# Fourth layer's tap sum reduced over columns on the Vector and Pool engines before three matmuls, first filter strip normalised in two parts, and one stage barrier folded away

A Trainium2 kernel in raw Bass, reviewed for correctness before it was run.

## The reference

~~~python
import numpy as np
import jax
import jax.numpy as jnp
def _softmax(x, axis=-1):
    return jax.nn.softmax(x, axis=axis)
def _gelu(x):
    return jax.nn.gelu(x, approximate=True)
def _silu(x):
    return jax.nn.silu(x)
def _sigmoid(x):
    return jax.nn.sigmoid(x)
def _layernorm(x, axis=-1, eps=1e-05):
    m = jnp.mean(x, axis=axis, keepdims=True)
    v = jnp.var(x, axis=axis, keepdims=True)
    return (x - m) / jnp.sqrt(v + eps)
def _scatter_add(tgt, idx, src, axis=0):
    return tgt.at[idx].add(src)
def _segment_sum(src, seg, n):
    return jax.ops.segment_sum(src, seg, n)
kernel_name = 'mk_conv_preact_d4_conv_nhwc64_r2_331e58'
def setup_inputs(seed: int=0):
    np.random.seed(seed)
    _w = jnp.asarray
    def _rec_inputs():
        import jax
        import jax.numpy as jnp
        _gk = jax.random.key(seed)
        x = -0.000125 + 0.9999 * jax.random.normal(jax.random.fold_in(_gk, 1), (8, 128, 128, 32), jnp.float32)
        return x
    x = _rec_inputs()
    def _L0_conv_setup():
        import jax, jax.numpy as jnp
        import numpy as np
        DIM, MULTI = (32, 4)
        B, H, W = (8, 128, 128)
        def _gelu(t):
            return jax.nn.gelu(t, approximate=False)
        key = jax.random.key(seed)
        k0, k1, k2, k3 = jax.random.split(key, 4)
        x = jax.random.normal(k0, (B, H, W, DIM), dtype=jnp.float32)
        w1 = jax.random.normal(k1, (DIM, MULTI), dtype=jnp.float32)
        wg = jax.random.normal(k2, (MULTI, DIM, DIM), dtype=jnp.float32) / np.float32(np.sqrt(DIM))
        w2 = jax.random.normal(k3, (DIM, MULTI), dtype=jnp.float32) / np.float32(np.sqrt(MULTI))
        return {'x': x, 'w1': w1, 'wg': wg, 'w2': w2}
    _L0_conv_all = _L0_conv_setup()
    _L0_conv_in = {k: v for k, v in _L0_conv_all.items() if k in ('w1', 'wg', 'w2')}
    del _L0_conv_all
    def _L1_conv_setup():
        import jax, jax.numpy as jnp
        import numpy as np
        from jax import lax
        def make_fir_kernel():
            k1 = np.array([1.0, 3.0, 3.0, 1.0], np.float32)
            k2 = np.outer(k1, k1)
            k2 /= np.sum(np.abs(k2))
            return k2.astype(np.float32)
        key = jax.random.key(seed)
        x = jax.random.normal(key, (16, 128, 128, 32), dtype=jnp.float32)
        kernel = jnp.asarray(make_fir_kernel())
        return {'x': x, 'kernel': kernel}
    _L1_conv_all = _L1_conv_setup()
    _L1_conv_in = {k: v for k, v in _L1_conv_all.items() if k in ('kernel',)}
    del _L1_conv_all
    def _L2_conv_setup():
        import jax, jax.numpy as jnp
        import numpy as np
        DIM = 32
        OUT_DIM = 32
        HEADS = 4
        WS = 8
        N = WS * WS
        QK_OUT = N * HEADS + OUT_DIM
        key = jax.random.key(seed)
        k1, k2, k3 = jax.random.split(key, 3)
        x = jax.random.normal(k1, (8, 128, 128, DIM), dtype=jnp.float32)
        W_qk = jax.random.normal(k2, (QK_OUT, DIM), dtype=jnp.float32) * (1.0 / np.sqrt(DIM))
        b_qk = jax.random.normal(k3, (QK_OUT,), dtype=jnp.float32) * 0.01
        temperature = jnp.full((HEADS,), 1.0 / np.sqrt(DIM), dtype=jnp.float32)
        return {'x': x, 'W_qk': W_qk, 'b_qk': b_qk, 'temperature': temperature}
    _L2_conv_all = _L2_conv_setup()
    _L2_conv_in = {k: v for k, v in _L2_conv_all.items() if k in ('W_qk', 'b_qk', 'temperature')}
    del _L2_conv_all
    def _L3_conv_setup():
        import jax, jax.numpy as jnp
        import numpy as np
        BN_EPS = 0.001
        LEAKY_ALPHA = 0.3
        K = 3
        S = 1
        key = jax.random.key(seed)
        k1, k2 = jax.random.split(key)
        B, H, W, C = (16, 64, 64, 32)
        inputs = jax.random.normal(k1, (B, H, W, C), dtype=jnp.float32)
        W1 = jax.random.normal(k2, (C, K * K), dtype=jnp.float32) * (1.0 / np.sqrt(C))
        b1 = jnp.zeros((K * K,), dtype=jnp.float32)
        gamma = jnp.ones((C,), dtype=jnp.float32)
        beta = jnp.zeros((C,), dtype=jnp.float32)
        return {'inputs': inputs, 'W1': W1, 'b1': b1, 'gamma': gamma, 'beta': beta}
    _L3_conv_all = _L3_conv_setup()
    _L3_conv_in = {k: v for k, v in _L3_conv_all.items() if k in ('W1', 'b1', 'gamma', 'beta')}
    del _L3_conv_all
    return {'x': x, 'L0_conv_w1': _L0_conv_in['w1'], 'L0_conv_wg': _L0_conv_in['wg'], 'L0_conv_w2': _L0_conv_in['w2'], 'L1_conv_kernel': _L1_conv_in['kernel'], 'L2_conv_W_qk': _L2_conv_in['W_qk'], 'L2_conv_b_qk': _L2_conv_in['b_qk'], 'L2_conv_temperature': _L2_conv_in['temperature'], 'L3_conv_W1': _L3_conv_in['W1'], 'L3_conv_b1': _L3_conv_in['b1'], 'L3_conv_gamma': _L3_conv_in['gamma'], 'L3_conv_beta': _L3_conv_in['beta']}
def reference(x, L0_conv_w1, L0_conv_wg, L0_conv_w2, L1_conv_kernel, L2_conv_W_qk, L2_conv_b_qk, L2_conv_temperature, L3_conv_W1, L3_conv_b1, L3_conv_gamma, L3_conv_beta):
    import jax
    import jax.numpy as jnp
    def _L0_conv_ref(x, w1, wg, w2):
        import jax, jax.numpy as jnp
        import numpy as np
        DIM, MULTI = (32, 4)
        B, H, W = (8, 128, 128)
        def _gelu(t):
            return jax.nn.gelu(t, approximate=False)
        y = _gelu(x[..., :, None] * w1)
        z = _gelu(jnp.einsum('bhwim,moi->bhwmo', y, wg))
        out = jnp.einsum('bhwmc,cm->bhwc', z, w2)
        return out
    def _L1_conv_ref(x, kernel):
        import jax, jax.numpy as jnp
        import numpy as np
        from jax import lax
        def make_fir_kernel():
            k1 = np.array([1.0, 3.0, 3.0, 1.0], np.float32)
            k2 = np.outer(k1, k1)
            k2 /= np.sum(np.abs(k2))
            return k2.astype(np.float32)
        C = x.shape[-1]
        xp = jnp.pad(x, ((0, 0), (1, 2), (1, 2), (0, 0)))
        w = jnp.tile(kernel[:, :, None, None], (1, 1, 1, C))
        out = lax.conv_general_dilated(xp, w, window_strides=(1, 1), padding='VALID', dimension_numbers=('NHWC', 'HWIO', 'NHWC'), feature_group_count=C)
        return out
    def _L2_conv_ref(x, W_qk, b_qk, temperature):
        import jax, jax.numpy as jnp
        import numpy as np
        DIM = 32
        OUT_DIM = 32
        HEADS = 4
        WS = 8
        N = WS * WS
        QK_OUT = N * HEADS + OUT_DIM
        B, H, W, _ = x.shape
        qk = jnp.einsum('bhwc,oc->bhwo', x, W_qk) + b_qk
        pad_h = -H % WS
        pad_w = -W % WS
        qk = jnp.pad(qk, ((0, 0), (0, pad_h), (0, pad_w), (0, 0)))
        Hp, Wp = (H + pad_h, W + pad_w)
        H1, W1 = (Hp // WS, Wp // WS)
        ck = OUT_DIM // HEADS
        q = qk[..., :N * HEADS]
        k = qk[..., N * HEADS:]
        q = q.reshape(B, WS, H1, WS, W1, HEADS, N)
        q = q.transpose(0, 2, 4, 5, 6, 1, 3).reshape(B, H1, W1, HEADS, N, WS * WS)
        k = k.reshape(B, WS, H1, WS, W1, HEADS, ck)
        k = k.transpose(0, 2, 4, 5, 6, 1, 3).reshape(B, H1, W1, HEADS, ck, WS * WS)
        attn = jnp.einsum('bxyhcp,bxyhdp->bxyhcd', q, k)
        attn = attn * temperature[None, None, None, :, None, None]
        out = attn.reshape(B, H1, W1, HEADS, WS, WS, ck)
        out = out.transpose(0, 3, 6, 1, 4, 2, 5).reshape(B, HEADS * ck, H1 * WS, W1 * WS)
        out = out[:, :, :H, :W]
        return out.transpose(0, 2, 3, 1)
    def _L3_conv_ref(inputs, W1, b1, gamma, beta):
        import jax, jax.numpy as jnp
        import numpy as np
        BN_EPS = 0.001
        LEAKY_ALPHA = 0.3
        K = 3
        S = 1
        B, H, W, C = inputs.shape
        nH = (H - K) // S + 1
        nW = (W - K) // S + 1
        ci = jnp.arange(nH) * S + K // 2
        cj = jnp.arange(nW) * S + K // 2
        centers = inputs[:, ci][:, :, cj]
        kernel = centers @ W1 + b1
        kernel = kernel.reshape(B, nH, nW, K, K, 1)
        hi = jnp.arange(nH)[:, None] * S + jnp.arange(K)[None, :]
        wi = jnp.arange(nW)[:, None] * S + jnp.arange(K)[None, :]
        patches = inputs[:, hi]
        patches = patches[:, :, :, wi]
        patches = patches.transpose(0, 1, 3, 2, 4, 5)
        weighted = patches * kernel
        yout = jnp.zeros_like(inputs).at[:, hi[:, None, :, None], wi[None, :, None, :], :].add(weighted)
        mean = jnp.mean(yout, axis=(0, 1, 2))
        var = jnp.var(yout, axis=(0, 1, 2))
        yn = (yout - mean) * jax.lax.rsqrt(var + BN_EPS) * gamma + beta
        return jnp.where(yn >= 0, yn, LEAKY_ALPHA * yn)
    def _gn(v, G=32, eps=1e-05):
        B_, H_, W_, C_ = v.shape
        g = v.reshape(B_, H_, W_, G, C_ // G)
        m = jnp.mean(g, axis=(1, 2, 4), keepdims=True)
        s = jnp.var(g, axis=(1, 2, 4), keepdims=True)
        return ((g - m) / jnp.sqrt(s + eps)).reshape(v.shape)
    def _ln_c(v, eps=1e-06):
        m = jnp.mean(v, axis=-1, keepdims=True)
        s = jnp.var(v, axis=-1, keepdims=True)
        return (v - m) / jnp.sqrt(s + eps)
    def _ln_t(v, eps=1e-05):
        m = jnp.mean(v, axis=-1, keepdims=True)
        s = jnp.var(v, axis=-1, keepdims=True)
        return (v - m) / jnp.sqrt(s + eps)
    def _to_tokens(v):
        B_, H_, W_, C_ = v.shape
        return v.reshape(B_, H_ * W_, C_)
    def _from_tokens(t, like):
        return t.reshape(like.shape)
    x = x + _L0_conv_ref(_gn(x), L0_conv_w1, L0_conv_wg, L0_conv_w2)
    x = x + _L1_conv_ref(_gn(x), L1_conv_kernel)
    x = x + _L2_conv_ref(_gn(x), L2_conv_W_qk, L2_conv_b_qk, L2_conv_temperature)
    x = x + _L3_conv_ref(_gn(x), L3_conv_W1, L3_conv_b1, L3_conv_gamma, L3_conv_beta)
    return x
_drawn_inputs = setup_inputs
def setup_inputs(seed=0):
    import zlib
    import numpy as np
    out = dict(_drawn_inputs(seed))
    spreads = {'L2_conv_temperature': (0.1767766922712326, 0.2),
     'L3_conv_b1': (0.0, 0.8),
     'L3_conv_gamma': (1.0, 0.2),
     'L3_conv_beta': (0.0, 0.1)}
    factors = {'L2_conv_b_qk': 7.649}
    for name, (base, spread) in spreads.items():
        noise = np.random.default_rng([zlib.crc32(name.encode()), seed]).standard_normal(out[name].shape)
        drawn = base * np.exp(spread * noise) if base else spread * noise
        out[name] = jnp.asarray(drawn.astype(out[name].dtype))
    for name, factor in factors.items():
        out[name] = (out[name] * factor).astype(out[name].dtype)
    return out
~~~

## The kernel before

This version passed the check below.

Parts that the change does not touch are left out, as marked.

~~~python
import numpy as np
import concourse.bass as bass
from concourse import mybir
from contextlib import ExitStack
P = 128
B, H, W, C = 8, 128, 128, 32
G = P // C
NS = B // G
PIX = W * H
MULTI = 4
HEADS, WS = 4, 8
CK = C // HEADS
NWIN = W // WS
N = WS * WS
TAPS = 4
PW, PH = 16, 8
OW = PW - TAPS + 1
OH = PH + TAPS - 1
STRIPS = -(-W // OW)
LAST_W = W - OW * (STRIPS - 1)
QUARTERS, QP = 4, 4
QH = QP * PH
PAIRS = QUARTERS * QP // 2
SPANS = {3: (0, 32), 4: (32, 48), 5: (48, 64), 6: (64, 80), 7: (80, 96), 8: (96, 128)}
COLS = 96
K9 = 9
BANK = 512
CHUNK = 4 * BANK
RING = 2
DEEP = 4
ROWS = 8
GN_EPS, BN_EPS, LEAKY = 1e-5, 1e-3, 0.3
FIELDS = [
# ... lines 34 to 42 left out
NCONST = _n
def build(nc, x, consts, choose, out):
    fp32 = mybir.dt.float32
    ALU = mybir.AluOpType
    ACT = mybir.ActivationFunctionType
    ds = bass.ds
    ctx = ExitStack()
    with ctx:
        def sb(name, cols):
            return ctx.enter_context(nc.sbuf_tensor(name, [P, cols], fp32))
        def sem(name):
            return ctx.enter_context(nc.semaphore(name))
        X = sb("X", NS * PIX)
        cst = sb("cst", NCONST)
        ST = sb("ST", NS * 4 * H)
        MW = NWIN * NWIN * (C + 1)
# ... lines 59 to 67 left out
        ps = ctx.enter_context(nc.psum_tensor("ps", [P, 8, BANK], fp32))
        X3 = X[:, :].rearrange("p (w h) -> p w h", h=H)
        X5 = X[:, :].rearrange("p (b w h) -> p b w h", w=W // 4, h=H)
        X4 = X[:, :].rearrange("p (j w h) -> p j w h", w=NWIN, h=H)
        def c(name, rows=slice(0, P)):
            a, n = AT[name]
            return cst[rows, a:a + n]
        ident = c("ident")
        wg = c("wg").rearrange("p (m n) -> p m n", m=MULTI)
        wq = c("wq").rearrange("p (h n) -> p h n", h=HEADS)
        shift = c("shift").rearrange("p (k n) -> p k n", k=3)
        rstd, nmr, minus_mean = co[:, 0:1], co[:, 1:2], co[:, 2:3]
        ve = co[:, 3:4]
        def columns(s, w):
            return X5[:, ds(s * 4, 4), ds(w, 1), :].rearrange("p b o h -> p (b o) h")
        def rows4(v):
            return v.rearrange("p (b h) -> p b h", b=4)
        def part(at, shape):
            n = int(np.prod(shape))
            v = work[:, at:at + n]
            names = "abcdef"[:len(shape)]
            pat = "p (" + " ".join(names) + ") -> p " + " ".join(names)
            return v.rearrange(pat, **{k: s for k, s in zip(names[1:], shape[1:])}), at + n
        LOADS, LW = 4, 8
        stage, _e = part(0, [LOADS, G, LW * C])
        lined, _ = part(_e, [RING, LW, G, C])
        yb, _e = part(0, [DEEP, CHUNK])
        zb, _e = part(_e, [RING, CHUNK])
        acc, _ = part(_e, [CHUNK])
        strip, _e = part(0, [DEEP, H, PW])
        patch, _ = part(_e, [DEEP, QP, P])
        mall, _e0 = part(0, [NWIN, NWIN, C + 1])
        xn, _e = part(_e0, [RING, NWIN, WS, WS])
        xw, _e = part(_e, [RING, 4, P])
        kh, _e = part(_e, [RING, 4, G, P])
        mh, _e = part(_e0, [RING, NWIN, G, C])
        rs, _e = part(_e, [RING, 4, P])
        qb, _ = part(_e, [RING, NWIN // 2, WS, WS])
        T, _e = part(0, [W + 2, G * K9])
        xc, _e = part(_e, [DEEP, BANK])
        s_rows, _e = part(_e, [W * G])
        sel, _e = part(_e, [W // 4, P])
        vb, _v = part(_e, [DEEP, BANK])
        xd, _ = part(_v, [RING, BANK])
        row, _o = part(0, [ROWS, BANK])
        assert _o <= (W + 2) * G * K9 and LOADS * G * LW * C <= (W + 2) * G * K9 + DEEP * BANK
        ob, _ = part(_e, [RING, G, 4, 4, C])
        ring_sems = {}
        def rsem(name, owner, ring=RING):
            s = sem(name)
            ring_sems.setdefault(owner, []).append((s, ring))
            return s
        def after(n, ring=RING):
            return n + 1 + ring
        def slot(n):
            return n + 1
        s_const = sem("consts_loaded")
        s_ident = sem("ident_loaded")
# ... lines 126 to 132 left out
        s_bank = sem("bank_copied")
        s_aggr = sem("moments_ready")
        s_pool = sem("pool_step")
        s_y = sem("y_ready")
        s_zp = sem("z_projected")
        s_zs = rsem("z_ready", "act")
        s_x1 = rsem("z_added", "dve")
        s_strip = sem("strip_ready")
        s_next = rsem("next_strip_ready", "pool")
        s_zero = sem("buffers_zeroed")
# ... lines 143 to 155 left out
        s_xb = rsem("query_bias_added", "dve", 1)
        s_xg = rsem("query_bias_added_second", "pool", 1)
        s_mh = sem("mh_ready")
        s_r = sem("r_summed")
        s_rc = rsem("r_copied", "act")
        s_xt = rsem("r_transposed", "pe")
        s_x3 = rsem("x3_written", "dve")
        s_xc = sem("x3n_ready")
        s_tp = rsem("t_projected", "pe", DEEP)
        s_td = rsem("t_stored", "dve", DEEP)
        s_sm = sem("s_summed")
        s_ss = sem("s_stored")
        s_sel = sem("sel_loaded")
        s_sc = sem("s_spread")
        s_v = [rsem("even_v_ready", "dve"), rsem("odd_v_ready", "pool")]
        s_so = rsem("odd_s_copied", "act")
        s_vm = rsem("odd_v_measured", "dve")
        s_g = sem("bn_step")
        s_fc = sem("out_s_spread")
        s_fv = rsem("out_v_ready", "dve", DEEP)
        s_fy = sem("out_y_ready")
        s_fl = sem("out_l_ready")
        s_fo = sem("out_sum_ready")
        s_ft = rsem("out_transposed", "pe", ROWS)
        s_fe = rsem("out_chunk_ready", "act", DEEP)
        s_out = [sem(f"chunk_stored{u}") for u in range(RING)]
        STAGES = 9
        UNITS = PIX // CHUNK * MULTI
        ENG = 5
        def alone(eng):
            eng.sem_inc(s_passed, 1)
        def stage_end(eng, s, k):
            eng.drain().then_inc(s_stage, 1)
            eng.wait_ge(s_stage, s * (STAGES * ENG) + (k + 1) * ENG)
            alone(eng)
        def start_rings(eng, owner):
            for s, ring in ring_sems.get(owner, []):
                eng.sem_inc(s, ring)
        def spread_s(s, n, bank):
            return nc.tensor.matmul(ps[:, bank, :], sel[:, n, :], ST[:, ds(s * (4 * H), 4 * H)], start=True, stop=True)
        def norm_strip(eng, done, s, t, u, lo, hi):
            eng.tensor_scalar(strip[:, u, :, lo:hi].rearrange("p h w -> p w h"),
                              X3[:, ds(s * W + t * OW + (lo - 1), hi - lo), :], rstd, nmr,
                              ALU.mult, ALU.add).then_inc(done, 1)
        block = ctx.enter_context(nc.Block())
        @block.sync
        def _(sp):
            def load(s, n, u):
                sp.dma_start(stage[:, u, :, :],
                             x[s * G:s * G + G, :, ds(n * LW, LW), :].rearrange("g h w c -> h g (w c)")
                             ).then_inc(s_load[u], 16)
            sp.dma_start(ident, consts[:, 0:P]).then_inc(s_ident, 16)
            for u in range(LOADS):
                load(0, u, u)
            sp.dma_start(cst[:, P:NCONST], consts[:, P:NCONST]).then_inc(s_const, 16)
            for s in range(NS):
                with sp.Fori(1, W // LW // LOADS) as i:
                    for u in range(LOADS):
                        sp.wait_ge(s_lined, i * 4 + (s * 16 + u - 3))
                        alone(sp)
                        load(s, i * LOADS + u, u)
                for k in range(STAGES):
                    if k == 5:
                        sp.dma_start(sel[:, :, :], choose[:, :, :]).then_inc(s_sel, 16)
                    if k == 7 and s + 1 < NS:
                        for u in range(LOADS):
                            load(s + 1, u, u)
                    sp.drain().then_inc(s_stage, 1)
                    sp.wait_ge(s_stage, s * (STAGES * ENG) + (k + 1) * ENG)
            with sp.Fori(0, NS) as s:
                with sp.Fori(0, 4) as i:
                    for u in range(RING):
                        sp.wait_ge(s_fe, after(s * 32 + i * 8 + (4 * u + 3), DEEP))
                        for g in range(G):
                            o = out.rearrange("i h (b w) c -> h i b (w c)", b=4)
                            o = o[:, ds(s * G + g, 1), :, ds(i * (8 * C) + 4 * C * u, 4 * C)].rearrange("h a b w -> h (a b) w")
                            sp.dma_start(o, ob[:, u, g, :, :, :].rearrange("p b w c -> p b (w c)")).then_inc(s_out[u], 16)
            for u in range(RING):
                sp.wait_ge(s_out[u], NS * 4 * 64 + 64)
        @block.tensor
        def _(pe):
# ... lines 237 to 240 left out
            with pe.Fori(0, NS) as s:
# ... lines 242 to 254 left out
                        pe.wait_ge(s_y, k + 1)
                        pe.wait_ge(s_zs, slot(k))
                        for b in range(4):
                            last = pe.matmul(ps[:, 4 * (m % 2) + b, :], wg[:, m, :], yb[:, m, b * BANK:(b + 1) * BANK],
                                             start=True, stop=True)
                        last.then_inc(s_zp, 1)
                stage_end(pe, s, 1)
                def to_patches(t, u, q):
                    nn = (s * STRIPS + t) * QUARTERS + q
                    if q == 0:
                        pe.wait_ge(s_next, s * (STRIPS - 2) + t + 1)
                        if u == 1:
                            pe.wait_ge(s_strip, s * 2 + 2)
                    pe.wait_ge(s_pc, slot(nn))
                    for k in range(QP):
                        rows = strip[:, u, q * QH + k * PH:q * QH + (k + 1) * PH, :]
                        last = pe.transpose(ps[:, q, k * P:k * P + P], rows.rearrange("p h w -> p (h w)"), ident)
                    last.then_inc(s_pt, 1)
                def filtered(t, q):
                    nn = (s * STRIPS + t) * QUARTERS + q
                    pe.wait_ge(s_pc, after(nn, DEEP))
                    for par in range(2):
                        pe.wait_ge(s_x2, slot(nn * 2 + par))
                        for k in range(par, QP, 2):
                            last = pe.matmul(ps[:, DEEP + 2 * (q % 2) + par, k // 2 * (OW * OH):(k // 2 + 1) * (OW * OH)],
                                             patch[:, q, k, :], c("fir"), start=True, stop=True)
                        last.then_inc(s_cv, 1)
                def strips(t, n, last=False):
                    for u in range(n):
                        for q in range(QUARTERS):
                            t1, q1 = u + (q + 1) // QUARTERS, (q + 1) % QUARTERS
                            if not (last and t1 == n):
                                to_patches(t + t1, t1 % DEEP, q1)
                            filtered(t + u, q)
                pe.wait_ge(s_strip, s * 2 + 1)
                to_patches(0, 0, 0)
                with pe.Fori(0, STRIPS // DEEP) as i:
                    strips(i * DEEP, DEEP)
                strips(STRIPS // DEEP * DEEP, STRIPS % DEEP, last=True)
                stage_end(pe, s, 2)
                def project(w1, n, xu, hf):
                    nn = s * 32 + n
                    if hf == 0:
                        pe.wait_ge(s_xn, s * 16 + w1 + 1)
                    pe.wait_ge(s_xw, slot(nn))
                    pe.wait_ge(s_kh, slot(nn))
                    for what, bank in ((ident, 0), (c("wk"), 2)):
                        for pp in range(4):
# ... lines 303 to 305 left out
                            if bank == 0:
                                pe.transpose(o, px, what)
                            else:
                                last = pe.matmul(o, px, what, start=True, stop=True)
                    last.then_inc(s_wt, 1)
# ... lines 311 to 340 left out
                def r_sum(w1, n, mu, hf):
# ... lines 342 to 345 left out
                    for hp in range(2):
                        for hd in range(HEADS):
                            mvg = mh[:, mu, 8 * hf + hp:8 * hf + hp + 7:2, :, hd * CK:hd * CK + CK]
                            o = ps[N * hp:N * hp + N, hf, :].rearrange("p (q g d) -> p q g d", q=4, g=G)
                            last = pe.matmul(o[:, :, :, hd * CK:hd * CK + CK], wq[:, hd, :], mvg,
                                             start=(hd == 0), stop=(hd == HEADS - 1))
                    last.then_inc(s_r, 1)
# ... lines 353 to 373 left out
                r_back(31, 1)
                stage_end(pe, s, 4)
                with pe.Fori(0, 8) as i:
                    for u in range(DEEP):
                        nn = s * 32 + i * DEEP + u
                        pe.wait_ge(s_xc, nn + 1)
                        pe.wait_ge(s_td, slot(nn))
                        for w in range(4):
                            last = pe.matmul(ps[:, u, w * COLS:w * COLS + COLS], xc[:, u, w * H:w * H + H], c("w9"),
                                             start=True, stop=True)
                        last.then_inc(s_tp, 1)
                stage_end(pe, s, 5)
                for k in range(K9):
                    ki, kj = divmod(k, 3)
                    mvg = T[:, 2 - kj:2 - kj + W, :].rearrange("p w (g k) -> p w g k", k=K9)[:, :, :, k]
                    last = pe.matmul(ps[:, 7, :], shift[:, ki, :], mvg, start=(k == 0), stop=(k == K9 - 1))
                last.then_inc(s_sm, 1)
                pe.wait_ge(s_ss, s + 1)
                for b in range(4):
                    last = pe.transpose(ps[:, 6, b * H:b * H + H], s_rows[:, b * P:b * P + P], ident)
                last.then_inc(s_sm, 1)
                stage_end(pe, s, 6)
                pe.wait_ge(s_sel, s * 16 + 16)
                for n in range(32):
                    pe.wait_ge(s_so if n % 2 else s_v[0], slot(s * 16 + n // 2))
                    spread_s(s, n, n % DEEP).then_inc(s_sc, 1)
                stage_end(pe, s, 7)
                stage_end(pe, s, 8)
            pe.wait_ge(s_g, 2)
            pe.matmul(ps[:, DEEP, 0:NS], c("mean8"), bns[:, 0:2], start=True, stop=True).then_inc(s_g, 1)
            pe.wait_ge(s_g, 7)
            pe.matmul(ps[:, DEEP + 1, 0:NS], c("mean8"), bns[:, 4:6], start=True, stop=True).then_inc(s_g, 1)
            with pe.Fori(0, NS) as s:
                def out_s(n):
                    pe.wait_ge(s_fv, slot(s * 32 + n))
                    spread_s(s, n, n % DEEP).then_inc(s_fc, 1)
                def out_t(n):
                    nn = s * 32 + n
                    pe.wait_ge(s_fo, nn + 1)
                    pe.wait_ge(s_fe, slot(nn))
# ... lines 414 to 424 left out
        def _(act):
# ... lines 426 to 430 left out
            with act.Fori(0, NS) as s:
                with act.Fori(0, 4) as i:
                    for b in range(8):
                        act.wait_ge(s_inst, s * 32 + i * 8 + b + 1)
                        act.activation(X[:, ds(s * PIX + i * 8 * BANK + b * BANK, BANK)], ps[:, b, :], ACT.Copy
                                       ).then_inc(s_bank, 1)
                act.activation(warm[:, 1:2], warm[:, 0:1], ACT.Gelu)
# ... lines 438 to 514 left out
                with act.Fori(0, 8) as i:
                    for u in range(DEEP):
                        nn = s * 32 + i * DEEP + u
                        act.wait_ge(s_tp, slot(nn))
                        act.activation(xc[:, u, :], X[:, ds(s * PIX + i * (DEEP * BANK) + u * BANK, BANK)], ACT.Identity,
                                       scale=rstd, bias=nmr).then_inc(s_xc, 1)
                stage_end(act, s, 5)
                stage_end(act, s, 6)
                with act.Fori(0, 8) as i:
                    for u in range(1, DEEP, 2):
                        nn = s * 16 + i * 2 + u // 2
                        act.wait_ge(s_sc, s * 32 + i * DEEP + (u + 1))
                        act.wait_ge(s_vm, slot(nn))
                        act.activation(rows4(xd[:, u // 2, :]), columns(s, i * DEEP + u), ACT.Identity, bias=minus_mean)
                        act.activation(vb[:, u, :], ps[:, u, :], ACT.Copy).then_inc(s_so, 1)
                stage_end(act, s, 7)
                stage_end(act, s, 8)
            for s in range(NS):
                def norm(n, u):
                    act.wait_ge(s_fv, after(s * 32 + n, DEEP))
                    act.activation(row[:, u, :], row[:, u, :], ACT.Identity, scale=bns[:, 12 + s:13 + s],
                                   bias=bns[:, 15:16]).then_inc(s_fy, 1)
                def lay(n, j, k, i):
                    act.wait_ge(s_ft, after(s * 32 + n, ROWS))
                    if j == 0:
                        act.wait_ge(s_out[k], s * 256 + i * 64 + 64)
                    o = ob[:, k, :, :, j, :].rearrange("p g b c -> p b g c")
                    act.activation(o, ps[:, DEEP + j, :].rearrange("p (b g c) -> p b g c", b=4, g=G), ACT.Copy
                                   ).then_inc(s_fe, 1)
                LEAD = 4
# ... lines 545 to 555 left out
        def _(dve):
            start_rings(dve, "dve")
            with dve.Fori(0, NS) as s:
                def measure(i, u):
                    for b in range(2 * u, 2 * u + 2):
                        dve.wait_ge(s_in, after(s * 32 + i * 8 + b) + RING)
                        dve.bn_stats(stats[:, ds(i * 48 + 6 * b, 6)], ps[:, b, :]).then_inc(s_inst, 1)
                def moments(n):
                    dve.drain()
                    dve.bn_aggr(mv[:, :], stats[:, 0:6 * n]).then_inc(s_aggr, 1)
                with dve.Fori(0, 4) as i:
                    for u in range(LOADS):
# ... lines 568 to 576 left out
                with dve.Fori(0, PIX // CHUNK) as i:
# ... lines 578 to 585 left out
                    dve.wait_ge(s_x1, after(k))
                    alone(dve)
                    for b in range(4):
                        dve.bn_stats(stats[:, ds(i * 24 + 6 * b, 6)], X[:, ds(s * PIX + i * CHUNK + b * BANK, BANK)])
                moments(32)
                stage_end(dve, s, 1)
                def add_pair(t, j, ow):
# ... lines 593 to 596 left out
                    src = ps[:, DEEP + 2 * (q % 2) + par, 0:2 * OW * OH].rearrange("p (k w h) -> p w k h", k=2, h=OH)
                    top = q * QH + par * PH - 2
                    if top >= 0 and top + 4 * PH <= H:
                        v = X3[:, ds(s * W + t * OW, ow), top:top + 4 * PH]
                        v = v.rearrange("p w (k h) -> p w k h", k=2)[:, :, :, 0:OH]
                        last = dve.tensor_tensor(v, v, src[:, 0:ow], ALU.add)
                    else:
                        for k in range(2):
                            h0 = top + k * 2 * PH
                            lo, n = max(0, -h0), min(OH, H - h0)
                            v = X3[:, ds(s * W + t * OW, ow), h0 + lo:h0 + n]
                            last = dve.tensor_tensor(v, v, src[:, 0:ow, k, lo:n], ALU.add)
                    last.then_inc(s_x2, 1)
                def measure_x2(t, j, ow):
                    lo, hi = SPANS[j]
                    dve.wait_ge(s_x2, after((s * STRIPS + t) * PAIRS + j - 1, 2 * RING))
                    alone(dve)
                    dve.bn_stats(stats[:, ds(t * (6 * len(SPANS)) + 6 * (j - 3), 6)],
                                 X3[:, ds(s * W + t * OW, ow), lo:hi])
                def add_strip(t, ow):
                    dve.wait_ge(s_next, s * (STRIPS - 2) + t + (2 if ow == OW else 1))
                    for j in range(PAIRS):
                        add_pair(t, j, ow)
                        if j in SPANS:
                            measure_x2(t, j, ow)
                    measure_x2(t, PAIRS, ow)
                dve.memset(strip[:, 0, :, 0:1], 0.0)
                norm_strip(dve, s_strip, s, 0, 0, 1, PW)
                norm_strip(dve, s_strip, s, 1, 1, 0, PW)
                dve.wait_ge(s_strip, s * 2 + 2)
                alone(dve)
                with dve.Fori(0, STRIPS // 3) as i:
                    for u in range(3):
                        add_strip(i * 3 + u, OW)
                add_strip(STRIPS - 1, LAST_W)
                moments(STRIPS * len(SPANS))
                stage_end(dve, s, 2)
                def norm_windows(w1, u):
                    dve.tensor_scalar(xn[:, u, :, :, :].rearrange("p h j i -> p j i h"),
                                      X4[:, ds(s * 8, 8), ds(w1, 1), :].rearrange("p j a (i h) -> p (j a) i h", i=WS),
                                      rstd, nmr, ALU.mult, ALU.add).then_inc(s_xn, 1)
                def keys(n, u):
                    nn = s * 32 + n
                    dve.wait_ge(s_wt, nn + 1)
                    dve.wait_ge(s_m, slot(nn))
                    for hp in range(2):
                        rows = slice(N * hp, N * hp + N)
                        k_in = ps[rows, 2 + u, :].rearrange("p (a g d) -> p a g d", a=4, g=G)
                        bias = c("bk", rows).rearrange("p (o g d) -> p o g d", o=1, g=G).broadcast_to([N, 4, G, C])
                        o = kh[rows, u, :, :, N * hp:N * hp + C]
                        last = dve.tensor_tensor(o, k_in, bias, ALU.add)
                    last.then_inc(s_kh, 1)
                dve.wait_ge(s_zero, s * 2 + 1)
# ... lines 650 to 660 left out
                dve.scalar_tensor_tensor(ksum[:, :], c("bkc").broadcast_to([P, NWIN * NWIN]), float(N),
                                         ps[:, 6, 0:NWIN * NWIN], ALU.mult, ALU.add)
                stage_end(dve, s, 3)
                dve.memset(mh[:, 0, :, :, :], 0.0).then_inc(s_zero0, 1)
                with dve.Fori(0, 16) as i:
                    def half_windows(hf):
                        return X3[:, ds(s * W + i * WS, WS), 64 * hf:64 * hf + 64]
                    def measure_x3(hf):
                        dve.wait_ge(s_x3, after(s * 32 + i * 2 + hf))
                        alone(dve)
                        dve.bn_stats(stats[:, ds(i * 12 + 6 * hf, 6)], half_windows(hf))
                    def windows(hf):
                        return half_windows(hf).rearrange("p j (q i) -> p j q i", i=WS)
                    dve.wait_ge(s_qb, s * 32 + i * 2 + 1)
                    dve.tensor_tensor(windows(0), windows(0), qb[:, 0, :, :, :].rearrange("p q j i -> p j q i"),
                                      ALU.add).then_inc(s_xb, 1)
                    for hf in range(2):
                        nn = s * 32 + i * 2 + hf
                        dve.wait_ge(s_xt, after(nn))
                        dve.wait_ge(s_xg if hf else s_xb, after(s * NWIN + i, 1))
                        src = ps[:, 2 + hf, :].rearrange("p (q j i) -> p j q i", j=WS, i=WS)
                        dve.tensor_tensor(windows(hf), windows(hf), src, ALU.add).then_inc(s_x3, 1)
                    measure_x3(0)
                    measure_x3(1)
                moments(32)
                stage_end(dve, s, 4)
                with dve.Fori(0, 8) as i:
                    for u in range(DEEP):
                        nn = s * 32 + i * DEEP + u
                        dve.wait_ge(s_tp, after(nn, DEEP))
                        o = T[:, ds(i * (4 * DEEP) + 4 * u + 1, 4), :]
                        bias = c("b9").rearrange("p (o n) -> p o n", o=1).broadcast_to([P, 4, G * K9])
                        src = ps[:, u, 0:4 * COLS].rearrange("p (w n) -> p w n", n=COLS)[:, :, 0:G * K9]
                        dve.tensor_tensor(o, src, bias, ALU.add).then_inc(s_td, 1)
                dve.drain()
                dve.memset(T[:, 0:2, :], 0.0)
                dve.memset(T[:, W:W + 2, :], 0.0)
                stage_end(dve, s, 5)
                dve.wait_ge(s_sm, s * 2 + 1)
                dve.tensor_copy(s_rows[:, :], ps[:, 7, :]).then_inc(s_ss, 1)
                dve.wait_ge(s_sm, s * 2 + 2)
                dve.tensor_copy(ST[:, ds(s * (4 * H), 4 * H)], ps[:, 6, :])
                stage_end(dve, s, 6)
                with dve.Fori(0, 8) as i:
                    def measure_v(u):
                        dve.wait_ge(s_v[u % 2], after(s * 16 + i * 2 + u // 2))
                        alone(dve)
                        o = dve.bn_stats(stats[:, ds(i * (6 * DEEP) + 6 * u, 6)], vb[:, u, :])
                        if u % 2:
                            o.then_inc(s_vm, 1)
                    for u in range(DEEP):
                        if u % 2 == 0:
                            dve.wait_ge(s_sc, s * 32 + i * DEEP + (u + 1))
                            dve.scalar_tensor_tensor(rows4(vb[:, u, :]), columns(s, i * DEEP + u), minus_mean,
                                                     rows4(ps[:, u, :]), ALU.add, ALU.mult).then_inc(s_v[0], 1)
                        if u:
                            measure_v(u - 1)
                    measure_v(DEEP - 1)
                moments(32)
                stage_end(dve, s, 7)
                dve.tensor_copy(vall[:, ds(s * 4, 2)], mv[:, :])
                dve.tensor_copy(vall[:, ds(s * 4 + 2, 1)], rstd)
                dve.tensor_copy(vall[:, ds(s * 4 + 3, 1)], minus_mean)
                stage_end(dve, s, 8)
            dve.wait_ge(s_g, 3)
            va = vall[:, :].rearrange("p (s k) -> p k s", k=4)
            steps = [3]
            def step(ins):
                ins.then_inc(s_g, 1)
                steps[0] += 1
                dve.wait_ge(s_g, steps[0])
            step(dve.tensor_reduce(bns[:, 8:9], ps[:, DEEP, 0:NS], mybir.AxisListType.X, ALU.add))
            step(dve.tensor_scalar(bns[:, 4:6], bns[:, 0:2], bns[:, 8:9], None, ALU.subtract))
            step(dve.tensor_tensor(bns[:, 4:6], bns[:, 4:6], bns[:, 4:6], ALU.mult))
            dve.tensor_tensor(bns[:, 4:6], bns[:, 4:6], bns[:, 2:4], ALU.add).then_inc(s_g, 1)
            dve.wait_ge(s_g, 8)
            steps[0] = 8
            step(dve.tensor_reduce(bns[:, 9:10], ps[:, DEEP + 1, 0:NS], mybir.AxisListType.X, ALU.add))
            dve.wait_ge(s_g, 11)
            steps[0] = 11
            step(dve.tensor_tensor(bns[:, 11:12], bns[:, 10:11], c("gamma"), ALU.mult))
            step(dve.tensor_tensor(bns[:, 12:14], va[:, 2, :], bns[:, 11:12].broadcast_to([P, 2]), ALU.mult))
            step(dve.tensor_tensor(bns[:, 14:15], bns[:, 8:9], bns[:, 11:12], ALU.mult))
            step(dve.tensor_tensor(bns[:, 15:16], c("beta"), bns[:, 14:15], ALU.subtract))
            for s in range(NS):
                def scaled(n, u):
                    dve.wait_ge(s_fc, n + (s * 32 + 1))
                    dve.wait_ge(s_ft, slot(n + s * 32))
                    dve.scalar_tensor_tensor(rows4(row[:, u, :]), columns(s, n), vall[:, 4 * s + 3:4 * s + 4],
                                             rows4(ps[:, u % DEEP, :]), ALU.add, ALU.mult).then_inc(s_fv, 1)
                def leaky(n, u):
                    dve.wait_ge(s_fy, n + (s * 32 + 1))
                    dve.scalar_tensor_tensor(row[:, u, :], row[:, u, :], LEAKY, row[:, u, :], ALU.mult, ALU.max
                                             ).then_inc(s_fl, 1)
                scaled(0, 0)
# ... lines 756 to 765 left out
        def _(pool):
# ... lines 767 to 772 left out
            PS = 18
            for s in range(NS):
# ... lines 775 to 781 left out
                def coefficients(k):
                    pool.wait_ge(s_aggr, s * 5 + k + 1)
                    step(pool.tensor_tensor(ve, mv[:, 1:2], c("gn_eps"), ALU.add),
                         pool.tensor_tensor(minus_mean, mv[:, 0:1], c("minus"), ALU.mult))
# ... lines 786 to 799 left out
                for t in range(2, STRIPS):
                    if t >= DEEP:
                        pool.wait_ge(s_pt, (s * STRIPS + t - DEEP + 1) * QUARTERS)
                    if t == STRIPS - 1:
                        pool.memset(strip[:, t % DEEP, :, LAST_W + 1:PW], 0.0)
                    norm_strip(pool, s_next, s, t, t % DEEP, 0, PW if t < STRIPS - 1 else LAST_W + 1)
                coefficients(2)
                stage_end(pool, s, 2)
                stage_end(pool, s, 3)
                pool.memset(mh[:, 1, :, :, :], 0.0).then_inc(s_zero, 1)
                with pool.Fori(0, NWIN) as w1:
                    half = NWIN // 2
                    for hf in range(2):
                        pool.wait_ge(s_xg if hf else s_xb, slot(s * NWIN + w1))
                        pool.tensor_tensor(
                            qb[:, hf, :, :, :].rearrange("p q j i -> p q (j i)"),
                            c("bq").rearrange("p (o n) -> p o n", o=1).broadcast_to([P, half, N]),
                            ksum[:, ds(w1 * NWIN + hf * half, half)].rearrange("p (q o) -> p q o", o=1
                                                                               ).broadcast_to([P, half, N]),
                            ALU.mult).then_inc(s_qb, 1)
                    pool.wait_ge(s_qb, s * 32 + w1 * 2 + 2)
                    v = X3[:, ds(s * W + w1 * WS, WS), half * WS:2 * half * WS].rearrange("p j (q i) -> p j q i", i=WS)
                    pool.tensor_tensor(v, v, qb[:, 1, :, :, :].rearrange("p q j i -> p j q i"), ALU.add
                                       ).then_inc(s_xg, 1)
                coefficients(3)
                assert cnt[0] == PS
                stage_end(pool, s, 4)
                stage_end(pool, s, 5)
                stage_end(pool, s, 6)
                with pool.Fori(0, 8) as i:
                    for u in range(1, DEEP, 2):
                        pool.wait_ge(s_so, i * 2 + after(s * 16 + u // 2))
                        pool.tensor_tensor(vb[:, u, :], xd[:, u // 2, :], vb[:, u, :], ALU.mult).then_inc(s_v[1], 1)
                stage_end(pool, s, 7)
                stage_end(pool, s, 8)
            va = vall[:, :].rearrange("p (s k) -> p k s", k=4)
            pool.tensor_tensor(bns[:, 0:2], va[:, 0, :], va[:, 2, :], ALU.mult).then_inc(s_g, 1)
            pool.tensor_tensor(bns[:, 2:4], va[:, 1, :], va[:, 2, :], ALU.mult)
            pool.drain()
            pool.tensor_tensor(bns[:, 2:4], bns[:, 2:4], va[:, 2, :], ALU.mult).then_inc(s_g, 1)
            pool.wait_ge(s_g, 9)
            pool.tensor_tensor(bns[:, 10:11], bns[:, 9:10], c("bn_eps"), ALU.add).then_inc(s_g, 1)
            pool.wait_ge(s_g, 10)
            pool.tensor_tensor(bns[:, 10:11], bns[:, 10:11], c("root"), ALU.pow).then_inc(s_g, 1)
            with pool.Fori(0, NS) as s:
                with pool.Fori(0, 32 // ROWS) as i:
                    for u in range(ROWS):
                        n = i * ROWS + u
                        pool.wait_ge(s_fl, s * 32 + i * ROWS + (u + 1))
                        pool.tensor_tensor(rows4(row[:, u, :]), columns(s, n), rows4(row[:, u, :]), ALU.add
                                           ).then_inc(s_fo, 1)
def constants(w1, wg, w2, fir, W_qk, b_qk, temperature, W9, b9, gamma, beta):
# ... lines 852 to 860 left out
    put("w2", np.tile(w2, (G, 1)))
    a = np.zeros((PH, PW, OW, OH), np.float32)
    for h in range(PH):
        for w in range(PW):
            for j in range(max(0, w - TAPS + 1), min(OW, w + 1)):
                a[h, w, j, h:h + TAPS] = fir[::-1, w - j]
# ... lines 867 to 872 left out
    put("temp", np.broadcast_to(np.tile(heads, G), (P, P)))
    put("bk", np.broadcast_to(np.tile(b_qk[N * HEADS:], G), (P, P)))
    put("bkc", np.tile(b_qk[N * HEADS:], G))
    put("tempc", np.tile(heads, G))
# ... lines 877 to 879 left out
    put("bq", np.tile(np.repeat(bq, CK, axis=0), (G, 1)))
# ... lines 881 to 884 left out
    put("b9", np.broadcast_to(np.tile(b9, G), (P, G * K9)))
# ... lines 886 to 890 left out
    put("mean8", np.tile(np.eye(C), (G, G)) / B)
    put("w1", np.tile(w1, (G, 1)))
    put("gamma", np.tile(gamma, G))
    put("beta", np.tile(beta, G))
# ... lines 895 to 897 left out
def kernel(x, L0_conv_w1, L0_conv_wg, L0_conv_w2, L1_conv_kernel, L2_conv_W_qk, L2_conv_b_qk, L2_conv_temperature,
# ... lines 899 to 910 left out
    ins = [nc.dram_tensor(k, a.shape, mybir.dt.float32, kind="ExternalInput").ap() for k, a in arrays.items()]
    out = nc.dram_tensor("out", (B, H, W, C), mybir.dt.float32, kind="ExternalOutput").ap()
# ... lines 913 to 915 left out
~~~

## The change

The change shortens three serial stretches of the kernel. The nine strided matmuls that sum the spatial weights become three contiguous ones, because DVE and Pool first add the three column taps of each kernel row into a new buffer `U`. The first strip of the filter layer is normalised in two row ranges so that PE can begin transposing the first quarter earlier. The closing copies into `vall` move ahead of the stage 7 barrier, so the ninth barrier is dropped and `STAGES` becomes 8.

~~~diff
--- before.py
+++ after.py
@@ -108,8 +108,9 @@
         s_rows, _e = part(_e, [W * G])
         sel, _e = part(_e, [W // 4, P])
         vb, _v = part(_e, [DEEP, BANK])
         xd, _ = part(_v, [RING, BANK])
+        U, _ = part(_v, [3, W, G])
         row, _o = part(0, [ROWS, BANK])
         assert _o <= (W + 2) * G * K9 and LOADS * G * LW * C <= (W + 2) * G * K9 + DEEP * BANK
         ob, _ = part(_e, [RING, G, 4, 4, C])
         ring_sems = {}
@@ -164,8 +165,10 @@
         s_tp = rsem("t_projected", "pe", DEEP)
         s_td = rsem("t_stored", "dve", DEEP)
         s_sm = sem("s_summed")
         s_ss = sem("s_stored")
+        s_u = sem("w_summed")
+        s_ug = sem("last_row_w_summed")
         s_sel = sem("sel_loaded")
         s_sc = sem("s_spread")
         s_v = [rsem("even_v_ready", "dve"), rsem("odd_v_ready", "pool")]
         s_so = rsem("odd_s_copied", "act")
@@ -178,9 +181,9 @@
         s_fo = sem("out_sum_ready")
         s_ft = rsem("out_transposed", "pe", ROWS)
         s_fe = rsem("out_chunk_ready", "act", DEEP)
         s_out = [sem(f"chunk_stored{u}") for u in range(RING)]
-        STAGES = 9
+        STAGES = 8
         UNITS = PIX // CHUNK * MULTI
         ENG = 5
         def alone(eng):
             eng.sem_inc(s_passed, 1)
@@ -192,8 +195,14 @@
             for s, ring in ring_sems.get(owner, []):
                 eng.sem_inc(s, ring)
         def spread_s(s, n, bank):
             return nc.tensor.matmul(ps[:, bank, :], sel[:, n, :], ST[:, ds(s * (4 * H), 4 * H)], start=True, stop=True)
+        def sum_w(eng, done, before, ki):
+            def weight(kj):
+                return T[:, 2 - kj:2 - kj + W, :].rearrange("p w (g k) -> p w g k", k=K9)[:, :, :, 3 * ki + kj]
+            eng.tensor_tensor(U[:, ki, :, :], weight(0), weight(1), ALU.add).then_inc(done, 1)
+            eng.wait_ge(done, before + 1)
+            eng.tensor_tensor(U[:, ki, :, :], U[:, ki, :, :], weight(2), ALU.add).then_inc(done, 1)
         def norm_strip(eng, done, s, t, u, lo, hi):
             eng.tensor_scalar(strip[:, u, :, lo:hi].rearrange("p h w -> p w h"),
                               X3[:, ds(s * W + t * OW + (lo - 1), hi - lo), :], rstd, nmr,
                               ALU.mult, ALU.add).then_inc(done, 1)
@@ -263,9 +272,11 @@
                     nn = (s * STRIPS + t) * QUARTERS + q
                     if q == 0:
                         pe.wait_ge(s_next, s * (STRIPS - 2) + t + 1)
                         if u == 1:
-                            pe.wait_ge(s_strip, s * 2 + 2)
+                            pe.wait_ge(s_strip, s * 3 + 3)
+                    if u == 0 and q == 1:
+                        pe.wait_ge(s_strip, s * 3 + 2)
                     pe.wait_ge(s_pc, slot(nn))
                     for k in range(QP):
                         rows = strip[:, u, q * QH + k * PH:q * QH + (k + 1) * PH, :]
                         last = pe.transpose(ps[:, q, k * P:k * P + P], rows.rearrange("p h w -> p (h w)"), ident)
@@ -285,9 +296,9 @@
                             t1, q1 = u + (q + 1) // QUARTERS, (q + 1) % QUARTERS
                             if not (last and t1 == n):
                                 to_patches(t + t1, t1 % DEEP, q1)
                             filtered(t + u, q)
-                pe.wait_ge(s_strip, s * 2 + 1)
+                pe.wait_ge(s_strip, s * 3 + 1)
                 to_patches(0, 0, 0)
                 with pe.Fori(0, STRIPS // DEEP) as i:
                     strips(i * DEEP, DEEP)
                 strips(STRIPS // DEEP * DEEP, STRIPS % DEEP, last=True)
@@ -382,12 +393,15 @@
                             last = pe.matmul(ps[:, u, w * COLS:w * COLS + COLS], xc[:, u, w * H:w * H + H], c("w9"),
                                              start=True, stop=True)
                         last.then_inc(s_tp, 1)
                 stage_end(pe, s, 5)
-                for k in range(K9):
-                    ki, kj = divmod(k, 3)
-                    mvg = T[:, 2 - kj:2 - kj + W, :].rearrange("p w (g k) -> p w g k", k=K9)[:, :, :, k]
-                    last = pe.matmul(ps[:, 7, :], shift[:, ki, :], mvg, start=(k == 0), stop=(k == K9 - 1))
+                for ki in (0, 2, 1):
+                    if ki == 2:
+                        pe.wait_ge(s_ug, s * 2 + 2)
+                    else:
+                        pe.wait_ge(s_u, s * 4 + (2 if ki == 0 else 4))
+                    last = pe.matmul(ps[:, 7, :], shift[:, ki, :], U[:, ki, :, :].rearrange("p w g -> p (w g)"),
+                                     start=(ki == 0), stop=(ki == 1))
                 last.then_inc(s_sm, 1)
                 pe.wait_ge(s_ss, s + 1)
                 for b in range(4):
                     last = pe.transpose(ps[:, 6, b * H:b * H + H], s_rows[:, b * P:b * P + P], ident)
@@ -397,9 +411,8 @@
                 for n in range(32):
                     pe.wait_ge(s_so if n % 2 else s_v[0], slot(s * 16 + n // 2))
                     spread_s(s, n, n % DEEP).then_inc(s_sc, 1)
                 stage_end(pe, s, 7)
-                stage_end(pe, s, 8)
             pe.wait_ge(s_g, 2)
             pe.matmul(ps[:, DEEP, 0:NS], c("mean8"), bns[:, 0:2], start=True, stop=True).then_inc(s_g, 1)
             pe.wait_ge(s_g, 7)
             pe.matmul(ps[:, DEEP + 1, 0:NS], c("mean8"), bns[:, 4:6], start=True, stop=True).then_inc(s_g, 1)
@@ -527,9 +540,8 @@
                         act.wait_ge(s_vm, slot(nn))
                         act.activation(rows4(xd[:, u // 2, :]), columns(s, i * DEEP + u), ACT.Identity, bias=minus_mean)
                         act.activation(vb[:, u, :], ps[:, u, :], ACT.Copy).then_inc(s_so, 1)
                 stage_end(act, s, 7)
-                stage_end(act, s, 8)
             for s in range(NS):
                 def norm(n, u):
                     act.wait_ge(s_fv, after(s * 32 + n, DEEP))
                     act.activation(row[:, u, :], row[:, u, :], ACT.Identity, scale=bns[:, 12 + s:13 + s],
@@ -620,11 +632,13 @@
                         if j in SPANS:
                             measure_x2(t, j, ow)
                     measure_x2(t, PAIRS, ow)
                 dve.memset(strip[:, 0, :, 0:1], 0.0)
-                norm_strip(dve, s_strip, s, 0, 0, 1, PW)
+                for rows in (slice(0, QH), slice(QH, H)):
+                    dve.tensor_scalar(strip[:, 0, rows, 1:PW].rearrange("p h w -> p w h"),
+                                      X3[:, ds(s * W, PW - 1), rows], rstd, nmr, ALU.mult, ALU.add).then_inc(s_strip, 1)
                 norm_strip(dve, s_strip, s, 1, 1, 0, PW)
-                dve.wait_ge(s_strip, s * 2 + 2)
+                dve.wait_ge(s_strip, s * 3 + 3)
                 alone(dve)
                 with dve.Fori(0, STRIPS // 3) as i:
                     for u in range(3):
                         add_strip(i * 3 + u, OW)
@@ -695,8 +709,10 @@
                 dve.drain()
                 dve.memset(T[:, 0:2, :], 0.0)
                 dve.memset(T[:, W:W + 2, :], 0.0)
                 stage_end(dve, s, 5)
+                for n, ki in enumerate((0, 1)):
+                    sum_w(dve, s_u, s * 4 + 2 * n, ki)
                 dve.wait_ge(s_sm, s * 2 + 1)
                 dve.tensor_copy(s_rows[:, :], ps[:, 7, :]).then_inc(s_ss, 1)
                 dve.wait_ge(s_sm, s * 2 + 2)
                 dve.tensor_copy(ST[:, ds(s * (4 * H), 4 * H)], ps[:, 6, :])
@@ -716,13 +732,14 @@
                         if u:
                             measure_v(u - 1)
                     measure_v(DEEP - 1)
                 moments(32)
-                stage_end(dve, s, 7)
+                dve.wait_ge(s_aggr, s * 5 + 5)
+                alone(dve)
                 dve.tensor_copy(vall[:, ds(s * 4, 2)], mv[:, :])
                 dve.tensor_copy(vall[:, ds(s * 4 + 2, 1)], rstd)
                 dve.tensor_copy(vall[:, ds(s * 4 + 3, 1)], minus_mean)
-                stage_end(dve, s, 8)
+                stage_end(dve, s, 7)
             dve.wait_ge(s_g, 3)
             va = vall[:, :].rearrange("p (s k) -> p k s", k=4)
             steps = [3]
             def step(ins):
@@ -824,15 +841,15 @@
                 coefficients(3)
                 assert cnt[0] == PS
                 stage_end(pool, s, 4)
                 stage_end(pool, s, 5)
+                sum_w(pool, s_ug, s * 2, 2)
                 stage_end(pool, s, 6)
                 with pool.Fori(0, 8) as i:
                     for u in range(1, DEEP, 2):
                         pool.wait_ge(s_so, i * 2 + after(s * 16 + u // 2))
                         pool.tensor_tensor(vb[:, u, :], xd[:, u // 2, :], vb[:, u, :], ALU.mult).then_inc(s_v[1], 1)
                 stage_end(pool, s, 7)
-                stage_end(pool, s, 8)
             va = vall[:, :].rearrange("p (s k) -> p k s", k=4)
             pool.tensor_tensor(bns[:, 0:2], va[:, 0, :], va[:, 2, :], ALU.mult).then_inc(s_g, 1)
             pool.tensor_tensor(bns[:, 2:4], va[:, 1, :], va[:, 2, :], ALU.mult)
             pool.drain()
~~~

## The check

The check is the build for the chip, then a run in the instruction-level simulator with its race detector on. The run must end, and the outputs must be finite and agree with the reference within bounds. The ways it can end:

A. it passes
B. a data race: two accesses to the same memory (SBUF, PSUM or DRAM) that nothing orders, a PSUM bank conflict among them
C. a semaphore race: a wait that different increments can meet, or an increment or clear that is not ordered with a wait and can change what the wait sees
D. deadlock or hang: instructions wait on each other for ever, whether the build finds the cycle, the simulator stops, or the run times out
E. NaN or inf turns up in an output or on the way
F. wrong values: finite, but they differ from the reference by more than the check allows
G. a read of memory that was never written or still holds another tile's data, or an access out of bounds
H. the build refuses the kernel: no space, an operand or instruction that the hardware rules do not allow, or a check of the builder such as low-precision accumulation
I. the chip stops the program with an error

## The review, before the run

**Placement of `U`.** Column offsets in `work`: `T` 0–4680, `xc` to 6728, `s_rows` to 7240, `sel` to 11336, `vb` to 13384. `xd` is 13384–14408 and `U` is 13384–14920, so the two overlap.
- `U` is written and read only between barriers 5 and 6. ACT writes `xd` after barrier 6, and every engine drains in `stage_end`.
- Stage 4's `rs` and `qb` (12544–14592) end at barrier 4.
- `kh` already reaches 15616, so the space exists.

**`U` producers against PE.**
- DVE raises `s_u` four times per `s`: row 0 gives `s*4+1` and `s*4+2`, row 1 gives `s*4+3` and `s*4+4`.
- Its own wait `before + 1` is `s*4+1`, then `s*4+3`, which covers the in-place second add.
- PE waits for `s*4+2` before `ki=0` and `s*4+4` before `ki=1`.
- Pool raises `s_ug` twice, and PE waits for `s*2+2` before `ki=2`.
- Each semaphore has one producer engine in program order. The three rows of `U` are disjoint ranges.
- DVE waits on `s_sm` only after both its sums, and Pool waits on nothing from PE here, so no cycle arises.

**`T` lifetime.** DVE and Pool now read `T` in stage 6. DVE's writes and edge memsets precede barrier 5. SP's early `load(s + 1, u, u)` overwrites `T` columns only at `k == 7`, after barrier 6.

**Indices and accumulation.**
- `weight(kj)` slices `2-kj:2-kj+W`, at most 130 rows, and picks tap `3*ki+kj`. This is the old matmul's index.
- `U` flattens as `(w g)`, matching the old free order and 512 columns of bank 7.
- The order is `(0, 2, 1)`, with start on 0 and stop on 1. `last` is the `ki=1` matmul, so `s_sm` still means the whole sum.
- Only the fp32 summation order changes.

**Split strip 0.**
- `s_strip` now rises three times per `s`. PE waits for `s*3+1` before quarter 0 (rows 0–31), `s*3+2` before quarter 1 and so 2 and 3, and `s*3+3` before strip 1.
- The column-0 memset precedes the first increment on the same engine, as before.
- Rows 0–31 and 32–127 occupy disjoint ranges, so DVE's second write does not touch what PE reads.
- DVE waits for `s*3+3` before it changes `X`.
- Pool reuses strip buffer 0 at `t = 4` behind `s_pt`. PE brings that to the count Pool waits for only after all four quarters, hence after both strip-0 waits.
- `X3[:, ds(s * W, PW - 1), rows]` matches the old `lo=1` range.

**Dropped barrier.**
- PE, ACT, DVE and Pool all lose `stage_end` 8, and SP loops over `range(STAGES)`. The `s` stride becomes 40, consistent with eight barriers of five engines.
- `k == 7` still lies inside the loop.
- `moments` runs in stages 0, 1, 2, 4 and 7, so the fifth `s_aggr` count is `s*5+5`, exactly the new wait before `mv` is copied.
- `rstd` and `minus_mean` were last written by `coefficients(3)` in stage 4. The next writes come after barrier 7, which drains DVE's copies.
- Pool reads `vall` only after the last barrier 7.

**Rules.** Pool and DVE touch only SBUF in `sum_w`. All inputs start at partition 0 and have two free dimensions. Two semaphores are added, far from a limit.

**Least trusted place.** The renumbered `s_strip` deserves the least trust, because a wait left in an unshown line with the old `s*2` count would pass too early. The consumers that need it, PE and DVE, are both shown updated. Pool orders strip reuse through `s_pt`, so no other consumer is needed.

Chances: A 91%, B 3%, C 2%, D 1%, E 0.5%, F 1%, G 0.5%, H 1%, I 0%.

Forecast: A

## The result

The version passed the check.

## Which parts matter

Each of these was run through the same check:

- the change without its part at lines 289 to 389 (from `pe.wait_ge(s_strip, s * 2 + 1)`) of the kernel before: failed with a data race ("RaceCondition: Single-core race (core 0) / READ(work) without proper synchronization with prior op WRITE(work) which is DVE instruction #649, but this READ is only synchronized with DVE instructions through #648. / Prior Instruction I-3252 : DVE Memset out=[dt.float32@work_set:[[15616, 128], [16, 128]]] mode=Const constant=0 ")
- the change without its part at lines 401 to 626 (from `stage_end(pe, s, 8)`) of the kernel before: deadlocked ("DeadlockException: Deadlock detected! / simulate(): machine quiescent with 13 timeline(s) still parked — deadlock: /   core 0 I-121: parked on SemWait { wait: SyncWait { sync_type: semaphore, id: 103, ant_name: Some("stage_ended"), wait_mode: sem_ge_imm, wait_value: Some(15), wait_reg: None }, receive_overhead_ns: 0 }")

## Why

The check passed because each renumbered or moved signal was changed at both its producer and its consumers. The two partial runs bear on one of them, `s_strip`.

**`s_strip`, now three per `s`.**
- DVE raises it once for rows 0–31 of strip 0, once for rows 32–127, and once for strip 1.
- PE waits for `pe.wait_ge(s_strip, s * 3 + 1)`, then `s * 3 + 2` before quarter 1, then `s * 3 + 3` before strip 1. DVE waits for `s * 3 + 3` before it changes `X`.
- The first increment follows `dve.memset(strip[:, 0, :, 0:1], 0.0)` on DVE.

**A stale consumer count.** With lines 289 to 389 left out, PE's first wait is `s * 2 + 1` again.
- At `s = 0` that is 1, the same as the new count. At `s = 1` it is 3, which the three increments of `s = 0` already meet.
- The reported race has a prior DVE Memset with pattern `[16, 128]`: 128 elements with a step of 16. That matches column 0 of one `strip` buffer, since `PW` is 16 and `H` is 128.
- The tool text does not name the reader or the trip. By the counts it can only be PE's transposes at `s = 1`.
- The same part also restored the nine matmuls over `T`. The race does not need them.

**A stale producer count.** With lines 401 to 626 left out, DVE raises `s_strip` only twice per `s`.
- In code order, PE's `pe.wait_ge(s_strip, s * 3 + 3)` for strip 1 stands before `stage_end(pe, s, 2)`. At `s = 0` it needs 3 and gets 2.
- An engine that has reached its own `stage_end` of stage 2 waits for all five increments. The parked value 15 equals `0 * 40 + (2 + 1) * 5`, which is that barrier and no other. So it waits for PE, and PE waits for an increment DVE never makes.
- PE's own parked line is not printed, so this link comes from the counts. The restored `stage_end(pe, s, 8)` and `stage_end(act, s, 8)` come later and are not reached.

**`U` over `xd`.** `U` takes columns 13384–14920 of `work`, and `xd` takes 13384–14408. The tool text gives a row of 15616, so `U` fits. `U` is written and read between barriers 5 and 6, and ACT fills `xd` only after barrier 6. `xd` covers rows 0 and 1 of `U`, so a read of those rows left in stage 7 with nothing else to order it could have raced with ACT; that is not run.

**Order inside the sum.** `eng.wait_ge(done, before + 1)` stands between the two adds of `sum_w`. PE waits for `s * 4 + 2`, `s * 2 + 2` and `s * 4 + 4`, each the second add of its row. A wait for the first add would have let the matmul read an unfinished sum; that is not run.

**The dropped barrier.** Barrier 7 and its drain used to stand between `bn_aggr` and the copy of `mv`. Now `dve.wait_ge(s_aggr, s * 5 + 5)` does this, with five `moments` calls per `s`. The Trainium skill's "VectorE: DVE Perf Modes" page reports stale reads when one DVE instruction reads what the one just before it wrote with no semaphore between them, so something has to order the two, and this wait does. Pool reads `vall` after the last barrier 7, which now follows DVE's copies. `STAGES = 8` makes the barrier stride 40, the same for all five engines.

**Not settled.** No run isolates `U`, the Pool share of the sum, or the move of the `vall` copies. Each of the two parts left out spans several edits.

## On a chip

The pass says nothing of the time saved on a chip. By the Trainium skill's "SBUF — State Buffer" page, a DVE instruction with two SBUF inputs and a GpSimd instruction that reads SBUF exclude each other on a shared port, and `sum_w` runs such adds on DVE and Pool in the same stage, so they may run one after the other.

## The review in hindsight

The forecast was right. The step that decided it was the recount of `s_strip`: "`s_strip` now rises three times per `s`", with each wait set beside its new value. The review also named this semaphore as the place of least trust and said that an old `s*2` count "would pass too early". The first partial run shows just that: with PE's wait back at `s * 2 + 1`, the read races with DVE's memset.

The review considered only a stale consumer. It did not say what a stale producer would do, which the second partial run shows to be a deadlock at barrier value 15. This took nothing from the forecast, since both sides were updated. The `U` overlap and the `s_aggr` count were worked through soundly, though no run isolates them.

## What to carry to other kernels

When a change alters how often a semaphore rises per outer trip, recompute every wait and every increment for the second trip as well as the first. Here the old and the new first wait agree at `s = 0` and differ only at `s = 1`. A consumer left on the smaller stride passes early and can race; a producer left on the smaller count starves the consumer, and the hang can show up as another engine parked at the next barrier. When a barrier goes, check what it ordered between engines and also what its drain ordered on the same engine, since the skill's VectorE page says that running on one engine in order does not by itself make a read after a write safe.
